# A change to a kernel

A Trainium2 kernel in raw Bass. Each change is traced through the code before it is run; then its result is given, and at the end why.

## The inputs

From the reference program:

~~~python
kernel_name = 'mk_decoder_postln_d4_seqx_r8_f91a09'
~~~

The reference program's inputs, by name, type and shape:

~~~text
x: float32 [16, 128, 256]
ctx_2048: float32 [16, 128, 256]
mask_BxS2_bk0: bool [16, 128]
L0_attn_Wq: float32 [256, 256]
L0_attn_Wk: float32 [256, 256]
L0_attn_Wv: float32 [256, 256]
L0_attn_Wo: float32 [256, 256]
L0_ffn_router_w: float32 [256, 16]
L0_ffn_router_b: float32 [16]
L0_ffn_expert_w: float32 [256, 256]
L0_ffn_expert_b: float32 [256]
L1_attn_w_qkvz: float32 [6144, 256]
L1_attn_w_ba: float32 [32, 256]
L1_attn_conv_w: float32 [4096, 4]
L1_attn_dt_bias: float32 [16]
L1_attn_A_log: float32 [16]
L1_attn_norm_weight: float32 [128]
L1_attn_w_out: float32 [256, 2048]
L1_xattn_time_decay: float32 [256]
L1_xattn_time_first: float32 [256]
L1_ffn_gate_w: float32 [16, 256]
L1_ffn_w_gate: float32 [16, 256, 176]
L1_ffn_w_up: float32 [16, 256, 176]
L1_ffn_w_down: float32 [16, 176, 256]
L1_ffn_sw_gate: float32 [256, 352]
L1_ffn_sw_up: float32 [256, 352]
L1_ffn_sw_down: float32 [352, 256]
L2_attn_wq: float32 [2048, 256]
L2_attn_wk: float32 [512, 256]
L2_attn_wv: float32 [512, 256]
L2_attn_wo: float32 [256, 2048]
L2_xattn_W_qkv: float32 [768, 256]
L2_xattn_W_o: float32 [256, 256]
L2_xattn_beta_q: float32 []
L2_xattn_beta_k: float32 []
L2_xattn_gate: float32 []
L2_xattn_log_tau: float32 []
L2_ffn_w_gate_up: float32 [1408, 256]
L2_ffn_w_down: float32 [256, 704]
L3_attn_w_qkv: float32 [256, 768]
L3_attn_b_qkv: float32 [768]
L3_attn_w_out: float32 [256, 256]
L3_attn_b_out: float32 [256]
L3_xattn_Wh: float32 [2, 128, 128]
L3_xattn_wg_w: float32 [256, 256]
L3_xattn_wo_w: float32 [256, 256]
L3_xattn_gn_gamma: float32 [256]
L3_xattn_gn_beta: float32 [256]
L3_ffn_w1: float32 [1024, 256]
L3_ffn_w2: float32 [256, 1024]
~~~

## The kernel

This version passes the check below. Parts that the changes do not touch are left out, as marked.

~~~python
from contextlib import ExitStack
import numpy as np
import concourse.bass as bass
from concourse import mybir
F32 = mybir.dt.float32
BF16 = mybir.dt.bfloat16
U32 = mybir.dt.uint32
I32 = mybir.dt.int32
U8 = mybir.dt.uint8
ALU = mybir.AluOpType
ACT = mybir.ActivationFunctionType
AX = mybir.AxisListType
B, S, D = 16, 128, 256
DC = D // 128
TOK = B * S
GROUP = 4
NEG = -1.0e30
class Shared:
    def __init__(self, nc, ctx, dram):
        self.nc, self.dram = nc, dram
        self.turn_next = True
        def sb(name, shape, dt=F32):
            return ctx.enter_context(nc.sbuf_tensor(name, shape, dt))
        self.x = sb("x_tok", [128, B, D])
        self.xT = sb("x_chan", [128, DC, TOK])
        self.mem = sb("ctx_tok", [128, B, D])
        self.memT = sb("ctx_chan", [128, DC, TOK])
        self.ident = sb("ident", [128, 128])
        self.identb = sb("identb", [128, 128], BF16)
        self.ones = sb("ones", [128, 128])
        self.stats = sb("ln_stats_buf", [128, B, 6])
# ... lines 32 to 38 stand in the diff
        self.nc, self.name, self.ctx = nc, name, ExitStack()
        self.sems = []
    def __enter__(self):
        return self
    def __exit__(self, *a):
        self.ctx.__exit__(*a)
        if a[0] is None:
            self.nc.clear_and_free_semaphores(self.sems)
            self.nc.all_engine_barrier()
    def sb(self, name, shape, dt=F32):
        return self.ctx.enter_context(self.nc.sbuf_tensor(f"{self.name}_{name}", shape, dt))
    def sem(self, name):
        self.sems.append(self.nc.alloc_semaphore(f"{self.name}_{name}"))
        return self.sems[-1]
    def sem_set(self, names):
        return {n: self.sem(n) for n in names.split()}
    def block(self):
        return self.ctx.enter_context(self.nc.Block())
# ... lines 57 to 59 left out
def pe_turn_x(pe, g, ready, turned, turned_out, first=0, stop=None):
    nc = g.nc
    for n in range(first, stop or TURNS) if g.turn_next else ():
        c, t0 = n % DC, n // DC * GROUP
        pe.wait_ge(ready, t0 + GROUP)
        if n >= 2:
            pe.wait_ge(turned_out, n - 1)
        for t in range(GROUP):
            mm = nc.tensor.transpose(g.ps[:, n % 2, t * 128:(t + 1) * 128],
                                     g.x[:, t0 + t, c * 128:(c + 1) * 128], g.ident[:])
        mm.then_inc(turned, 1)
def act_turn_x(act, g, turned, turned_out, first=0, stop=None):
    nc = g.nc
    for n in range(first, stop or TURNS) if g.turn_next else ():
        c, t0 = n % DC, n // DC * GROUP
        act.wait_ge(turned, n + 1)
        nc.scalar.activation(g.xT[:, c, t0 * 128:(t0 + GROUP) * 128], g.ps[:, n % 2, :],
                             ACT.Copy).then_inc(turned_out, 1)
# ... lines 78 to 94 left out
        nc.vector.tensor_scalar(g.x[:, t, :], g.x[:, t, :], g.moments[:, t, 0:1], g.rstd[:, t:t + 1],
                                ALU.subtract, ALU.mult).then_inc(ln_out, 1)
def act_norm(act, g, ln_mean, ln_sqrt):
# ... lines 98 to 129 stand in the diff
        block = L.block()
        @block.sync
        def _(sp):
            sp.dma_start(out.rearrange("b s d -> s b d"), g.x[:]).then_inc(stored, 16)
            sp.wait_ge(stored, 16)
HEADS, HD = 16, 16
PAIR = 2
def per_tile(L, name, shape, dt=F32):
# ... lines 138 to 140 left out
def layer0_attention(nc, g):
# ... lines 142 to 144 left out
def narrow_attention(nc, g, name, rotary):
    HALF_HEADS = HEADS // 2
    RING = 4
    with Layer(nc, name) as L:
        w = L.sb("w", [128, DC, 3 * D])
        wo = L.sb("wo", [128, DC, D])
        ropes = L.sb("ropes", [128, 2, HD // 2])
        maskb = L.sb("maskb", [128, 4, 128], BF16)
        maskf = L.sb("maskf", [128, 128])
        fill = L.sb("fill", [128, 128])
        bias = L.sb("bias", [128, 4 * D])
# ... lines 156 to 164 left out
        o = L.sb("o", [128, HEADS, HD])
        oT = L.sb("oT", [128, DC, 128])
        shifted = L.sb("shifted", [128, HEADS, 128])
# ... lines 168 to 174 stand in the diff
        tokens_back = ps[:, 6, :].rearrange("p (h e) -> p h e", e=32)
        block = L.block()
        def half_banks(h):
            return by_head(ps[:, 2 * h:2 * h + 2, :])
        def heads(t, h):
# ... lines 180 to 201 stand in the diff
            A = nc.scalar.activation
            def queries_moved(i):
                if not rotary:
                    return
                act.wait_ge(s["qk_proj"], i + 1)
                if i:
                    act.wait_ge(s["rope_products"], i)
                A(qk[:].rearrange("p h a e -> p (h a e)"), ps[:, 4, :], ACT.Copy).then_inc(s["qk_out"], 1)
            def values_moved(i):
                if not rotary:
                    return
                act.wait_ge(s["v_proj"], i + 1)
                A(vals[:, i % RING, :, 0:HD], ps[:, 5, 0:D].rearrange("p (h e) -> p h e", h=HEADS), ACT.Copy).then_inc(s["v_out"], 1)
            def packed(i):
                act.wait_ge(s["packed"], i + 1)
                A(qT[:, i % 2], ps[:, 4, :].rearrange("p (q n) -> p q n", n=128), ACT.Copy).then_inc(s["qT_out"], 1)
                A(kT[:, i % 2], ps[:, 5, :].rearrange("p (q n) -> p q n", n=128), ACT.Copy).then_inc(s["kT_out"], 1)
            def exps(i, h):
                act.wait_ge(s["shifted"], 2 * i + h + 1)
                A(heads(probs, h), heads(shifted, h), ACT.Exp, scale=HD ** -0.5).then_inc(s["exped"], 1)
            def probs_moved(i, h):
                act.wait_ge(s["probs_turned"], 2 * i + h + 1)
                A(heads(probsT, h), half_banks(h), ACT.Copy).then_inc(s["probs_out"], 1)
            def wide_moved(i):
                act.wait_ge(s["pv"], i + 1)
                A(wideT[:], ps[:, 6, :].rearrange("p (q n) -> p q n", n=128), ACT.Copy).then_inc(s["wide_out"], 1)
# ... lines 228 to 234 stand in the diff
                if i < 2:
                    packed(i)
            for i in range(B):
                if i:
                    wide_moved(i - 1)
                if i + 2 < B:
                    packed(i + 2)
# ... lines 242 to 257 left out
        def _(v):
# ... lines 259 to 261 left out
            def front(i):
                if i:
                    v.wait_ge(s["packed"], i)
                if not rotary:
                    v.wait_ge(s["qk_proj"], i + 1)
                    V.tensor_tensor(rot[:, :, 0:HD], ps[:, 4, :].rearrange("p (h e) -> p h e", e=HD),
                                    bias[:, 0:2 * D].rearrange("p (h e) -> p h e", e=HD), ALU.add).then_inc(s["roped"], 1)
                    v.wait_ge(s["v_proj"], i + 1)
                    V.tensor_tensor(vals[:, i % RING, :, 0:HD], ps[:, 5, 0:D].rearrange("p (h e) -> p h e", h=HEADS),
                                    bias[:, 2 * D:3 * D].rearrange("p (h e) -> p h e", h=HEADS), ALU.add).then_inc(s["v_out"], 1)
                    return
                v.wait_ge(s["qk_out"], i + 1)
                if i:
                    v.wait_ge(s["roped"], 2 * i)
                V.tensor_tensor(t1[:], qk[:], cs, ALU.mult)
                V.tensor_tensor(t2[:, :, 0, :], qk[:, :, 1, :], sn, ALU.mult)
                V.tensor_tensor(t2[:, :, 1, :], qk[:, :, 0, :], sn, ALU.mult).then_inc(s["rope_products"], 1)
                v.wait_ge(s["rope_products"], i + 1)
                V.tensor_tensor(rot[:, :, 0:HD // 2], t1[:, :, 0, :], t2[:, :, 0, :], ALU.subtract).then_inc(s["roped"], 1)
                V.tensor_tensor(rot[:, :, HD // 2:HD], t1[:, :, 1, :], t2[:, :, 1, :], ALU.add).then_inc(s["roped"], 1)
            def normalise(i):
                v.wait_ge(s["back"], i + 1)
                V.reciprocal(sums[:], tokens_back[:, :, HD]).then_inc(s["inverted"], 1)
                v.wait_ge(s["inverted"], i + 1)
                V.tensor_tensor(o[:].rearrange("p (q n) e -> p n q e", n=4), tokens_back[:, :, 0:HD].rearrange("p (n q) e -> p n q e", n=4),
# ... lines 287 to 294 stand in the diff
                sc, sh = half_banks(h), heads(shifted, h)
                mx = rowmax[:, h * HALF_HEADS:(h + 1) * HALF_HEADS]
                at = 2 * i + h + 1
                v.wait_ge(s["scores"], i + 1)
                if not rotary:
                    V.tensor_tensor(sh, sc, bc(fill[:], 1, HALF_HEADS), ALU.max).then_inc(s["filled"], 1)
                    v.wait_ge(s["filled"], at)
                    sc = sh
# ... lines 303 to 309 stand in the diff
            for i in range(3):
                front(i)
            for i in range(B):
                for h in range(2):
                    shift(i, h)
                if i:
                    normalise(i - 1)
# ... lines 317 to 321 left out
            normalise(B - 1)
# ... lines 323 to 326 left out
        def _(pe):
            mm_, turn = nc.tensor.matmul, nc.tensor.transpose
            def project(bank, i, n0, n1):
                for c in range(DC):
# ... lines 331 to 336 stand in the diff
            def project_v(i):
                if i:
                    pe.wait_ge(s["kT_out"], i)
                project(5, i, 2 * D, 3 * D).then_inc(s["v_proj"], 1)
            def pack(i):
                pe.wait_ge(s["roped"], (i + 1) * (2 if rotary else 1))
                pe.wait_ge(s["v_out"], i + 1)
                for n in range(8):
                    mm = turn(ps[:, 4 + n // 4, n % 4 * 128:(n % 4 + 1) * 128],
                              rot[:, 4 * n:4 * n + 4, :].rearrange("p h e -> p (h e)"), g.ident[:])
                mm.then_inc(s["packed"], 1)
            def scores(i):
                pe.wait_ge(s["qT_out"], i + 1)
                pe.wait_ge(s["kT_out"], i + 1)
# ... lines 351 to 359 left out
            def turn_probs(i, h):
                pe.wait_ge(s["exped"], 2 * i + h + 1)
                for k in range(HALF_HEADS):
                    mm = turn(half_banks(h)[:, k, :], heads(probs, h)[:, k, :], g.ident[:])
                mm.then_inc(s["probs_turned"], 1)
            def values(i, h):
                pe.wait_ge(s["probs_out"], 2 * i + h + 1)
                if i:
                    pe.wait_ge(s["normed"], i)
# ... lines 369 to 374 left out
            def turn_back(i):
                pe.wait_ge(s["wide_out"], i + 1)
                for q in range(4):
                    mm = turn(ps[:, 6, q * 128:(q + 1) * 128], wideT[:, q, :], g.ident[:])
                mm.then_inc(s["back"], 1)
            def turn_output(i):
                pe.wait_ge(s["normed"], i + 1)
                if i:
                    pe.wait_ge(s["added"], i)
                of = o[:].rearrange("p h e -> p (h e)")
                for c in range(DC):
# ... lines 386 to 402 stand in the diff
                    values(i - 1, 1)
                if i + 2 < B:
# ... lines 405 to 411 left out
                turn_probs(i, 0)
# ... lines 413 to 427 left out
def layer0_cross(nc, g):
    with Layer(nc, "l0x") as L:
# ... lines 430 to 433 left out
        probs = L.sb("probs", [128, B, 128])
# ... lines 435 to 438 left out
        s = L.sem_set("loaded scores chain exped probs_turned probs_out read added "
                      "ln_stats ln_mean ln_sqrt ln_out x_turned x_turned_out")
        ps = g.ps
        block = L.block()
        @block.sync
        def _(sp):
            m = g.dram["mask"].rearrange("(a b) k -> a (b k)", a=1)
            sp.dma_start(valid8[:].rearrange("p b k -> p (b k)"), m.broadcast_to([128, B * 128])).then_inc(s["loaded"], 16)
        @block.tensor
        def _(pe):
# ... lines 449 to 455 left out
            for i in range(B):
                mm = nc.tensor.transpose(ps[:, 2 + i // 4, i % 4 * 128:(i % 4 + 1) * 128], probs[:, i, :], g.ident[:])
                if i % 4 == 3:
                    mm.then_inc(s["probs_turned"], 1)
            for i in range(B):
# ... lines 461 to 466 left out
                nc.tensor.matmul(ps[:, bank, i % 2 * 256:(i % 2 + 1) * 256], probsT[:, i, :],
                                 g.mem[:, i, :], start=True, stop=True).then_inc(s["read"], 1)
            pe_turn_x(pe, g, s["ln_out"], s["x_turned"], s["x_turned_out"])
        @block.vector
        def _(v):
# ... lines 472 to 486 left out
            nc.vector.tensor_reduce(rsum[:], probs[:], AX.X, ALU.add).then_inc(s["chain"], 1)
# ... lines 488 to 500 left out
        def _(act):
            act.wait_ge(s["chain"], 7)
            nc.scalar.activation(probs[:], sc[:], ACT.Exp, scale=D ** -0.5).then_inc(s["exped"], 1)
            for n in range(4):
                act.wait_ge(s["probs_turned"], n + 1)
                nc.scalar.activation(probsT[:, 4 * n:4 * n + 4, :], ps[:, 2 + n, :].rearrange("p (b n) -> p b n", b=4),
                                     ACT.Copy).then_inc(s["probs_out"], 1)
            act_norm(act, g, s["ln_mean"], s["ln_sqrt"])
            act_turn_x(act, g, s["x_turned"], s["x_turned_out"])
ROUTED = 16
CHOSEN = TOK // ROUTED
def layer0_ffn(nc, g):
    with Layer(nc, "l0f") as L:
# ... lines 514 to 525 left out
        s = L.sem_set("loaded logits chain exped score_turned score_out gated weights wt_out expert expert_out "
                      "added ln_stats ln_mean ln_sqrt ln_out x_turned x_turned_out")
        ps = g.ps
        block = L.block()
        @block.sync
        def _(sp):
            sp.dma_start(rw[:], g.dram["L0_ffn_router_w"].rearrange("(c p) n -> p c n", p=128)).then_inc(s["loaded"], 16)
            sp.dma_start(rb[:], g.dram["L0_ffn_router_b"].broadcast_to([128, ROUTED])).then_inc(s["loaded"], 16)
            sp.dma_start(ew[:], g.dram["L0_ffn_expert_w"].rearrange("(c p) n -> p c n", p=128)).then_inc(s["loaded"], 16)
            sp.dma_start(eb[:], g.dram["L0_ffn_expert_b"]).then_inc(s["loaded"], 16)
# ... lines 536 to 599 left out
        def _(act):
            act.wait_ge(s["chain"], 3)
            nc.scalar.activation(lg[:], lg[:], ACT.Exp).then_inc(s["exped"], 1)
            act.wait_ge(s["score_turned"], 1)
            nc.scalar.activation(score[:], ps[0:ROUTED, 4:8, :].rearrange("p a n -> p (a n)"), ACT.Copy).then_inc(s["score_out"], 1)
            for n in range(B // 2):
                act.wait_ge(s["expert"], n + 1)
                nc.scalar.activation(y[:, 2 * n:2 * n + 2, :], ps[:, n % 2, :].rearrange("p (t n) -> p t n", t=2), ACT.Copy).then_inc(s["expert_out"], 1)
            act_norm(act, g, s["ln_mean"], s["ln_sqrt"])
            act_turn_x(act, g, s["x_turned"], s["x_turned_out"])
KH, VH = 8, 16
# ... lines 611 to 617 left out
def layer1_delta(nc, g):
    with Layer(nc, "l1a") as L:
        wp = L.sb("wp", [128, DC, 512])
        wz = L.sb("wz", [128, DC, 256])
        wo = L.sb("wo", [128, 2, D])
# ... lines 623 to 635 left out
        turned = g.mem[:, 12, :].rearrange("p (a n) -> p a n", a=2)
# ... lines 637 to 652 left out
        s = L.sem_set(
# ... lines 654 to 661 left out
        block = L.block()
# ... lines 663 to 673 left out
        def heads(t, half):
            return t[:, half * HALF:(half + 1) * HALF, :]
# ... lines 676 to 687 left out
        def _(sp):
# ... lines 689 to 692 left out
            for n, name in enumerate(("l1a_dt", "l1a_alog")):
                sp.dma_start(gates[:, n, :], d[name].broadcast_to([128, VH])).then_inc(s["loaded"], 16)
            for t, name in ((outer, "outer_blocks"), (fold, "fold_ident")):
                sp.dma_start(t[:], d[name]).then_inc(s["rest_loaded"], 16)
            sp.dma_start(floor.rearrange("p (k n) -> p k n", n=S), bc(d["diagonal_floor"], 1, HALF)).then_inc(s["rest_loaded"], 16)
            sp.dma_start(nw[:], d["l1a_nw"]).then_inc(s["rest_loaded"], 16)
            sp.dma_start(wz[:].rearrange("p c n -> p (c n)"), d["l1a_wz"][0]).then_inc(s["wz_loaded"], 16)
            sp.dma_start(wo[:].rearrange("p h n -> p (h n)"), d["l1a_wo"][0]).then_inc(s["wo_loaded"], 16)
            sp.wait_ge(s["rows_begun"], 1)
            for h in range(2):
                sp.dma_start(rows_mem[:, h], turned[:, h, :]).then_inc(s["rows_out"], 16)
# ... lines 704 to 715 left out
            sp.wait_ge(s["zeroed"], 3)
            for i in range(ROUNDS):
# ... lines 718 to 750 left out
                if i % 2 == 0 and i:
                    sp.wait_ge(s["out"], 2 * i)
                    sp.dma_start(wo[:].rearrange("p h n -> p (h n)"), d["l1a_wo"][k]).then_inc(s["wo_loaded"], 16)
                if i + 1 < ROUNDS:
                    spread_norms(i + 1)
# ... lines 756 to 763 stand in the diff
            P = nc.gpsimd
            def square_keys(i):
                if i:
# ... lines 767 to 769 left out
            def scale_out(k):
                pool.wait_ge(s["wo_loaded"], 16 * k + 16)
                P.tensor_scalar(wo[:], wo[:], nw[:, 0:1], -1.0, ALU.mult, ALU.mult).then_inc(s["wo_scaled"], 1)
# ... lines 773 to 776 left out
            P.memset(y[:, 0:PITCH:BLK + 1], 1.0).then_inc(s["zeroed"], 1)
            square_keys(0)
            P.memset(x0[:], 0.0).then_inc(s["zeroed"], 1)
            P.memset(xT0[:], 0.0).then_inc(s["zeroed"], 1)
            pool.wait_ge(s["rest_loaded"], 16 * 4)
            scale_out(0)
            for i in range(ROUNDS):
                for h in range(2):
# ... lines 785 to 787 left out
                    P.tensor_tensor(heads(al, h), heads(aT, h), bc(outer[:], 1, HALF), ALU.mult).then_inc(s["al_made"], 1)
# ... lines 789 to 793 left out
        def _(pe):
# ... lines 795 to 879 left out
            def round_(i):
# ... lines 881 to 897 left out
                if more:
                    pe.wait_ge(s["wp_loaded"], 16 * ((i + 1) // 2) + 16)
                    for u in range(2):
                        pe.wait_ge(s["v_out"], 2 * i + u + 1)
                        project(i + 1, u)
                if i:
                    for h in range(2):
                        pe.wait_ge(s["normed"], 2 * i - 1 + h)
                        if more:
                            pe.wait_ge(s["tap"], 4 * i + 5 + h)
                        else:
                            pe.wait_ge(s["v_out"], 2 * i + h + 1)
# ... lines 910 to 991 left out
            pe.wait_ge(s["x_turned_out"], TURNS // 2)
            for h in range(2):
                pe.wait_ge(s["normed"], 2 * ROUNDS - 1 + h)
# ... lines 995 to 1130 left out
        def _(v):
# ... lines 1132 to 1178 left out
            def normalise(i, u):
                v.wait_ge(s["norm_in"], 16 * i + 16)
                V.scalar_tensor_tensor(conv[:, u, :], conv[:, u, :], (1.0, 128 ** -0.5)[u], sq[:, u, :], ALU.mult,
                                       ALU.mult).then_inc(s["kq_normed"], 1)
# ... lines 1183 to 1261 left out
                V.tensor_tensor(heads(go, h), heads(go, h), bc(rs[:, HALF * h:HALF * h + HALF], 2, 128), ALU.mult).then_inc(s["normed"], 1)
# ... lines 1263 to 1265 left out
                V.tensor_tensor(t, unit(h).rearrange("p (b n) -> p b n", n=D), t, ALU.add).then_inc(s["added"], 1)
# ... lines 1267 to 1361 left out
        block = L.block()
        @block.sync
        def _(sp):
            sp.dma_start(tf[:], g.dram["L1_xattn_time_first"]).then_inc(s["loaded"], 16)
            sp.dma_start(td[:], g.dram["L1_xattn_time_decay"]).then_inc(s["loaded"], 16)
        @block.gpsimd
        def _(pool):
            for c in range(DC):
                pool.wait_ge(s["args"], 3 * c + 3)
                nc.gpsimd.tensor_tensor(prev[:], prev[:], a[:], ALU.subtract).then_inc(s["prev_shifted"], 1)
                pool.wait_ge(s["weights"], 4 * c + 3)
                nc.gpsimd.tensor_tensor(qv[:], q[:], g.memT[:, c, :], ALU.mult).then_inc(s["qv_made"], 1)
        @block.tensor
        def _(pe):
            for n in range(DC * QUADS):
                pe.wait_ge(s["y_done"], n // QUADS + 1)
                if n >= QUADS:
                    pe.wait_ge(s["added"], n - QUADS + 1)
                for j in range(GROUP):
                    t = n % QUADS * GROUP + j
                    mm = nc.tensor.transpose(ps[:, 2 + n % QUADS, j * 128:(j + 1) * 128],
                                             y[:, t * 128:(t + 1) * 128], g.ident[:])
                mm.then_inc(s["y_turned"], 1)
            pe_turn_x(pe, g, s["ln_out"], s["x_turned"], s["x_turned_out"])
        @block.scalar
        def _(act):
            act.wait_ge(s["loaded"], 32)
            nc.scalar.activation(td[:], td[:], ACT.Exp).then_inc(s["exped"], 1)
            for c in range(DC):
                act.wait_ge(s["args"], 3 * c + 2)
                nc.scalar.activation(decay[:], decay[:], ACT.Exp).then_inc(s["weights"], 1)
                nc.scalar.activation(fresh[:], fresh[:], ACT.Exp).then_inc(s["weights"], 1)
                act.wait_ge(s["args"], 3 * c + 3)
                nc.scalar.activation(q[:], q[:], ACT.Exp).then_inc(s["weights"], 1)
                act.wait_ge(s["prev_shifted"], c + 1)
                nc.scalar.activation(prev[:], prev[:], ACT.Exp).then_inc(s["weights"], 1)
            act_norm(act, g, s["ln_mean"], s["ln_sqrt"])
            act_turn_x(act, g, s["x_turned"], s["x_turned_out"])
# ... lines 1400 to 1444 left out
                V.tensor_tensor(x4, x4, ps[:, 2 + n % QUADS, :].rearrange("p (t e) -> p t e", t=GROUP), ALU.add).then_inc(s["added"], 1)
# ... lines 1446 to 1463 left out
        which = L.sb("which", [128, B, 8], U32)
# ... lines 1465 to 1468 left out
        before = L.sb("before", [128, B, EXPERTS])
# ... lines 1470 to 1490 left out
        block = L.block()
# ... lines 1492 to 1512 left out
        def _(pool):
            nc.gpsimd.memset(y[:], 0.0).then_inc(s["zeroed"], 1)
            pool.wait_ge(s["zeroed"], 1)
            pool.dma_start(rows_in.rearrange("(e p) n -> p e n", p=128), y[:]).then_inc(s["zeros_put"], 16)
            pool.wait_ge(s["zeros_put"], 16)
            pool.wait_ge(s["routed"], 2)
            for t in range(B):
                for k in range(TOP):
                    nc.gpsimd.indirect_dma_start(rows_in, bass.IndirectOffsetOnAxis(put[:, k, t:t + 1], 0), g.x[:, t, :], None,
                                                 bounds_check=SLOTS - 1, oob_is_err=False).then_inc(s["scattered"], 16)
            pool.wait_ge(s["stored"], 16)
            for t in range(B):
                if t >= 2:
                    pool.wait_ge(s["combined"], t - 1)
                for k in range(TOP):
                    nc.gpsimd.indirect_dma_start(back[:, t % 2, k, :], None, rows_out, bass.IndirectOffsetOnAxis(get[:, k, t:t + 1], 0),
                                                 bounds_check=SLOTS - 1, oob_is_err=False).then_inc(s[("gathered_even", "gathered_odd")[t % 2]], 16)
# ... lines 1530 to 1725 left out
KV = 4
def layer2_attention(nc, g):
    with Layer(nc, "l2a") as L:
# ... lines 1729 to 1731 left out
        wo = L.sb("wo", [128, HEADS, D])
        maskf = L.sb("maskf", [128, 128])
# ... lines 1734 to 1738 left out
        ready = L.sb("ready", [128, KV, 128])
# ... lines 1740 to 1742 left out
        probs = L.sb("probs", [128, HEADS, 128])
        probsT = L.sb("probsT", [128, HEADS, 128])
        rowmax = L.sb("rowmax", [128, HEADS])
        s = L.sem_set("loaded w_loaded mask_made staged queries keys values q_out k_out v_out vals_moved scores maxed "
# ... lines 1747 to 1749 left out
        HALF_HEADS = HEADS // 2
        SHARE = HEADS // KV
        block = L.block()
        def half_banks(h):
            return by_head(ps[:, 2 * h:2 * h + 2, :])
        def next_banks(h):
            return by_head(ps[:, 4 + 2 * h:6 + 2 * h, :])
        def heads(t, h):
            return t[:, h * HALF_HEADS:(h + 1) * HALF_HEADS, :]
# ... lines 1759 to 1764 left out
        def _(sp):
            d = g.dram
            sp.dma_start(wk[:], d["l2a_wk"].rearrange("(c p) (h n) -> p c h n", p=128, h=KV)).then_inc(s["loaded"], 16)
            sp.dma_start(wv[:], d["l2a_wv"].rearrange("(c p) n -> p c n", p=128)).then_inc(s["loaded"], 16)
            sp.dma_start(maskf[:], d["window"]).then_inc(s["loaded"], 16)
            sp.dma_start(wq[:], d["l2a_wq"].rearrange("(c p) (h n) -> p c h n", p=128, h=HEADS)).then_inc(s["w_loaded"], 16)
            sp.dma_start(wo[:], d["l2a_wo"].rearrange("(h p) n -> p h n", p=128)).then_inc(s["w_loaded"], 16)
        @block.scalar
        def _(act):
            A = nc.scalar.activation
            def stage(i):
                A(xi[:], g.xT[:, :, bass.ts(i, 128)], ACT.Copy).then_inc(s["staged"], 1)
            def kv_out(i):
# ... lines 1778 to 1782 left out
                A(ready[:], ps[:, 5, :].rearrange("p (h n) -> p h n", h=KV), ACT.Copy).then_inc(s["v_out"], 1)
            def queries_out(i, h):
                act.wait_ge(s["queries"], i * 2 + (h + 1))
                A(heads(qT, h), next_banks(h), ACT.Copy).then_inc(s["q_out"], 1)
            def exps(i, h):
                act.wait_ge(s["shifted"], i * 2 + (h + 1))
                A(heads(probs, h), heads(shifted, h), ACT.Exp, scale=128 ** -0.5).then_inc(s["exped"], 1)
            def step(i, first, last):
# ... lines 1791 to 1796 left out
                for h in range(2):
                    act.wait_ge(s["probs_turned"], i * 2 + (h + 1))
                    A(heads(probsT, h), half_banks(h), ACT.Copy).then_inc(s["probs_out"], 1)
                    if not last:
                        queries_out(i + 1, h)
                for h in range(2):
                    act.wait_ge(s["pv"], i * 2 + (h + 1))
                    A(heads(oT, h), half_banks(h), ACT.Copy).then_inc(s["o_out"], 1)
# ... lines 1805 to 1812 left out
        def _(v):
            V = nc.vector
            def shift(i, h):
                mx = rowmax[:, h * HALF_HEADS:(h + 1) * HALF_HEADS]
                v.wait_ge(s["scores"], i * 2 + (h + 1))
                V.tensor_reduce(mx, half_banks(h), AX.X, ALU.max).then_inc(s["maxed"], 1)
                v.wait_ge(s["maxed"], i * 2 + (h + 1))
                V.tensor_tensor(heads(shifted, h), half_banks(h), bc(mx, 2, 128), ALU.subtract).then_inc(s["shifted"], 1)
            def normalise(i, h):
                rs = rsum[:, h * HALF_HEADS:(h + 1) * HALF_HEADS]
                v.wait_ge(s["exped"], i * 2 + (h + 1))
                V.tensor_reduce(rs, heads(probs, h), AX.X, ALU.add).then_inc(s["summed"], 1)
                v.wait_ge(s["summed"], i * 2 + (h + 1))
                V.tensor_scalar(rs, rs, 1e-9, None, ALU.max).then_inc(s["rs"], 1)
                v.wait_ge(s["rs"], i * 4 + (2 * h + 1))
                V.reciprocal(rs, rs).then_inc(s["rs"], 1)
                v.wait_ge(s["rs"], i * 4 + (2 * h + 2))
                V.tensor_tensor(heads(probs, h), heads(probs, h), bc(rs, 2, 128), ALU.mult).then_inc(s["normed"], 1)
            def add(i):
                v.wait_ge(s["out"], i + 1)
                V.tensor_tensor(g.x[:, i, :], ps[:, 6, 0:D], g.x[:, i, :], ALU.add).then_inc(s["added"], 1)
                dve_stats(v, g, i, (s["added"], i + 1), s["ln_stats"])
            def step(i, first, last):
                if not first:
                    v.wait_ge(s["pv"], i * 2)
                v.wait_ge(s["v_out"], i + 1)
# ... lines 1839 to 1848 stand in the diff
            add(B - 1)
            v.wait_ge(s["added"], B)
            dve_norm(v, g, s["ln_stats"], s["ln_mean"], s["ln_sqrt"], s["ln_out"], have_stats=True)
        @block.tensor
        def _(pe):
            mm_, turn = nc.tensor.matmul, nc.tensor.transpose
            def project_kv(i):
                for h in range(KV):
                    for c in range(DC):
                        mm = mm_(ps[:, 4, h * 128:(h + 1) * 128], wk[:, c, h, :], g.xT[:, c, bass.ts(i, 128)], start=c == 0, stop=c == 1)
# ... lines 1859 to 1863 left out
            def project_q(i, h):
                for k in range(HALF_HEADS):
                    for c in range(DC):
                        mm = mm_(next_banks(h)[:, k, :], wq[:, c, h * HALF_HEADS + k, :], g.xT[:, c, bass.ts(i, 128)], start=c == 0, stop=c == 1)
                mm.then_inc(s["queries"], 1)
            def scores(i, h):
                pe.wait_ge(s["k_out"], i + 1)
                pe.wait_ge(s["q_out"], i * 2 + (h + 1))
                for q in (2 * h, 2 * h + 1):
                    mm_(ps[:, q, :], g.identb[:], maskb[:].rearrange("p h n -> p (h n)"), start=True, stop=False)
# ... lines 1874 to 1879 stand in the diff
                    mm = mm_(ps[:, 6, 0:D], oT[:, h, :], wo[:, h, :], start=h == 0, stop=h == HEADS - 1)
                mm.then_inc(s["out"], 1)
            def step(i, first, last):
# ... lines 1883 to 1889 left out
                if not first:
                    output(i - 1)
                if not last:
# ... lines 1893 to 1907 stand in the diff
                    for k in range(h * HALF_HEADS, (h + 1) * HALF_HEADS):
                        mm = mm_(half_banks(h)[:, k % HALF_HEADS, :], vals[:, k // SHARE, :], probsT[:, k, :], start=True, stop=True)
                    mm.then_inc(s["pv"], 1)
            pe.wait_ge(s["loaded"], 48)
            pe.wait_ge(s["mask_made"], 1)
            project_kv(0)
            pe.wait_ge(s["k_out"], 1)
            pe.wait_ge(s["v_out"], 1)
            pe.wait_ge(s["w_loaded"], 32)
# ... lines 1917 to 1922 stand in the diff
def layer2_cross(nc, g):
    with Layer(nc, "l2x") as L:
        wq = L.sb("wq", [128, DC, D])
        wo = L.sb("wo", [128, DC, D])
# ... lines 1927 to 1929 left out
        qT = L.sb("qT", [128, DC, TOK])
# ... lines 1931 to 1933 left out
        probs = L.sb("probs", [128, B, 128])
# ... lines 1935 to 1938 left out
        s = L.sem_set("loaded queries q_out scores chain kept exped knobs_exp probs_turned probs_out read "
# ... lines 1940 to 1942 left out
        block = L.block()
        @block.sync
        def _(sp):
            d = g.dram
            sp.dma_start(wq[:], d["l2x_wq"].rearrange("(c p) n -> p c n", p=128)).then_inc(s["loaded"], 16)
            sp.dma_start(wo[:], d["l2x_wo"].rearrange("(c p) n -> p c n", p=128)).then_inc(s["loaded"], 16)
            sp.dma_start(knobs[:], d["l2x_knobs"].broadcast_to([128, 4])).then_inc(s["loaded"], 16)
        @block.tensor
        def _(pe):
# ... lines 1952 to 1969 left out
            mm.then_inc(s["probs_turned"], 1)
# ... lines 1971 to 1990 left out
        def _(act):
# ... lines 1992 to 1999 left out
            nc.scalar.activation(probs[:], sc[:], ACT.Exp).then_inc(s["exped"], 1)
            act.wait_ge(s["probs_turned"], 1)
# ... lines 2002 to 2008 left out
        def _(v):
# ... lines 2010 to 2040 left out
            V.tensor_tensor(probs[:], probs[:], keep[:], ALU.mult).then_inc(s["kept"], 1)
# ... lines 2042 to 2056 left out
def quantised_ffn(nc, g, name, inner, halves):
# ... lines 2058 to 2062 left out
    with Layer(nc, name) as L:
# ... lines 2064 to 2091 left out
        s = L.sem_set("loaded const chain diag_made rows rows_out wq xq_done turned turned_out pair_scales up gu_done act_done "
# ... lines 2093 to 2097 left out
        block = L.block()
# ... lines 2099 to 2117 left out
        def _(sp):
            sp.dma_start(w1[:], g.dram[f"{name}_w1"].rearrange("(k p) n -> p k n", p=128)).then_inc(s["loaded"], 16)
            sp.dma_start(w2[:], g.dram[f"{name}_w2"].rearrange("(k p) n -> p k n", p=128)).then_inc(s["loaded"], 16)
        @block.gpsimd
        def _(pool):
            P = nc.gpsimd
            P.memset(unround[:], -ROUND).then_inc(s["const"], 1)
            for t in range(PAIR):
                P.memset(back[t][:], 0.0).then_inc(s["added"], 1)
            with pool.Fori(0, B // PAIR) as j:
                for t in range(PAIR):
                    pool.wait_ge(s["back_made"], j * PAIR + (t + 1 + PAIR))
                    P.tensor_tensor(g.x[:, bass.ds(j * PAIR + t, 1), :], g.x[:, bass.ds(j * PAIR + t, 1), :], back[t][:].unsqueeze(1), ALU.add).then_inc(s["added"], 1)
        @block.tensor
        def _(pe):
# ... lines 2133 to 2139 left out
            for n, (what, c, k0, k1) in enumerate(turns):
                if n >= 4:
                    pe.wait_ge(s["turned_out"], n - 3)
                for k in range(k0, k1):
                    mm = nc.tensor.transpose(bits[4 + n % 4][0:rows_of(what, k), (k - k0) * 128:(k - k0 + 1) * 128], source(what, c, k), g.identb[:])
                mm.then_inc(s["turned"], 1)
            pe.wait_ge(s["turned_out"], len(turns))
# ... lines 2147 to 2175 left out
        def _(act):
# ... lines 2177 to 2182 left out
            for n, (what, c, k0, k1) in enumerate(turns):
                act.wait_ge(s["turned"], n + 1)
                A(target(what, c, k0, k1), bits[4 + n % 4][0:rows_of(what, k0), 0:(k1 - k0) * 128].rearrange("p (k n) -> p k n", n=128),
                  ACT.Copy).then_inc(s["turned_out"], 1)
            curve = ACT.Gelu_apprx_tanh if ternary else ACT.Silu
            A(g.scratch[:], g.ones[:, 0:1], curve)
            def step(j, last):
# ... lines 2190 to 2192 left out
                for t in range(PAIR):
                    act.wait_ge(s["h_scaled"], j * PAIR + (t + 1))
                    A(hq[t][:], h[t][:], ACT.Identity, bias=unround[:, 0:1]).then_inc(s["hq_done"], 1)
# ... lines 2196 to 2206 left out
        def _(v):
# ... lines 2208 to 2231 left out
            V.tensor_tensor(diag[:, C1:, :], bc(g.ident[:], 1, DC), bc(sc2[:], 2, 128), ALU.mult).then_inc(s["diag_made"], 1)
# ... lines 2233 to 2272 left out
def layer3_retention(nc, g):
    with Layer(nc, "l3x") as L:
        wh = L.sb("wh", [128, RH, 128])
        wg = L.sb("wg", [128, DC, D])
        wo = L.sb("wo", [128, DC, D])
# ... lines 2278 to 2287 left out
        s = L.sem_set("loaded proj proj_out vals_made vals_out scores chain read read_out gn gn_sqrt gate "
                      "gated o_turned o_turned_out out added ln_stats ln_mean ln_sqrt ln_out x_turned x_turned_out")
        ps = g.ps
        block = L.block()
        PROJ = [(kT, g.memT, h, t) for h in range(RH) for t in range(4)] + [(qT, g.xT, h, t) for h in range(RH) for t in range(4)]
        @block.sync
        def _(sp):
            d = g.dram
            sp.dma_start(wh[:], d["l3x_wh"].rearrange("h p n -> p h n")).then_inc(s["loaded"], 16)
            sp.dma_start(wg[:], d["l3x_wg"].rearrange("(c p) n -> p c n", p=128)).then_inc(s["loaded"], 16)
            sp.dma_start(wo[:], d["l3x_wo"].rearrange("(c p) n -> p c n", p=128)).then_inc(s["loaded"], 16)
            sp.dma_start(decay[:], d["retention_decay"]).then_inc(s["loaded"], 16)
            for n, name in enumerate(("l3x_gamma", "l3x_beta")):
                sp.dma_start(gb[:, n, :], d[name].broadcast_to([128, D])).then_inc(s["loaded"], 16)
# ... lines 2302 to 2414 left out
                V.tensor_tensor(g.x[:, i, :], ps[:, 2 + i // 2 % 2, i % 2 * D:(i % 2 + 1) * D], g.x[:, i, :], ALU.add).then_inc(s["added"], 1)
                dve_stats(v, g, i, (s["added"], i + 1), s["ln_stats"])
            v.wait_ge(s["added"], B)
            dve_norm(v, g, s["ln_stats"], s["ln_mean"], s["ln_sqrt"], s["ln_out"], have_stats=True)
SUBLAYERS = [layer0_attention, layer0_cross, layer0_ffn, layer1_delta, layer1_wkv, layer1_moe, layer2_attention, layer2_cross, layer2_ffn, layer3_attention, layer3_retention, layer3_ffn]
TOKEN_MAJOR = [layer2_ffn, layer3_ffn]
# ... lines 2421 to 2427 stand in the diff
        store_out(nc, g, out)
def decay_masks():
    gam = (1.0 - 2.0 ** (-5.0 - np.arange(RH))).astype(np.float32)
    pos = np.arange(S, dtype=np.float32)
    expo = pos[None, :] - pos[:, None]
    d = np.where(expo[None] <= 0, gam[:, None, None] ** expo[None], 0.0)
    d = d / np.sqrt(d.sum(-1))[:, None, :] / np.sqrt(128.0)
    return d.transpose(2, 0, 1).astype(np.float32)
def shape_constants():
# ... lines 2437 to 2444 left out
    c["iota16"] = np.broadcast_to(np.arange(EXPERTS, dtype=np.float32), (128, EXPERTS))
    c["earlier"] = (pos[:, None] < pos[None, :]).astype(np.float32)
    q, k = pos[:, None], pos[None, :]
    c["window"] = np.where((k <= q) & ((k < 4) | (k >= q - 31)), 0.0, NEG).astype(np.float32)
    c["retention_decay"] = decay_masks()
    c["diagonal_floor"] = np.where(q == k, 0.0, NEG).astype(np.float32)
    c["outer_blocks"] = (q // BLK < k // BLK).astype(np.float32)
    c["fold_ident"] = np.tile(np.eye(64, dtype=np.float32), (2, 1))
    ahead = pos[None, :] > pos[:, None]
# ... lines 2454 to 2463 stand in the diff
        t[n] = a[n].reshape(1, -1)
    for n in ("L0_ffn_router_w", "L0_ffn_expert_w"):
        t[n] = a[n]
    for n in ("L1_xattn_time_first", "L1_xattn_time_decay"):
        t[n] = a[n].reshape(DC, 128).T
    t["l2a_wq"], t["l2a_wk"], t["l2a_wv"], t["l2a_wo"] = (a[f"L2_attn_{n}"].T for n in ("wq", "wk", "wv", "wo"))
    t["l2x_wq"] = a["L2_xattn_W_qkv"][:D].T
    t["l2x_wo"] = a["L2_xattn_W_o"].T
    t["l2x_knobs"] = np.stack([a[f"L2_xattn_{n}"] for n in ("beta_q", "beta_k", "gate", "log_tau")]).reshape(1, 4)
# ... lines 2473 to 2476 left out
    heads = a["L1_attn_w_qkvz"].reshape(KH, 6, 128, D)
# ... lines 2478 to 2490 left out
def kernel(**inputs):
# ... lines 2492 to 2496 left out
    arrays, dram = {}, {}
    for name, a in {**layouts(inputs), **shape_constants()}.items():
# ... lines 2499 to 2501 left out
        dram[name] = nc.dram_tensor(f"in_{name}_dram", a.shape, dt, kind="ExternalInput").ap()
# ... lines 2503 to 2506 left out
~~~

## The check

Each version is built for the chip and then run in the instruction-level simulator with its race detector on. The run must end, and the outputs must be finite and agree with the reference within bounds. A version can fail by a data race, a semaphore race, a deadlock, NaN or inf, wrong values, a read of memory that it has not written, or a refusal by the build. The simulator fills memory that was never written with NaN and refuses most reads of bytes that still belong to an earlier tile. The race detector takes semaphore waits and drains, with what follows from them, as order. Queue order serves between TensorE's matmuls and transposes, except in the row-tile case below; on another engine it does not order a compute instruction's write after an earlier compute instruction's read, whatever the distance. It also counts as data races, when nothing orders them, two engines on one PSUM bank and 32-partition quadrant, reads included; two matmuls from different row tiles of one tiling mode into one bank and quadrant; and two Pool instructions in which different Q7 cores both read or both write the same 16 partitions, the cores being counted from each operand's start partition. A wait on an engine's compute instruction covers its earlier compute instructions. Most reads of SBUF or PSUM bytes last written under another tensor's name are refused, padding included.

## Change 1, to the kernel above

~~~diff
--- before.py
+++ after.py
@@ -32,7 +32,6 @@
         self.moments = sb("ln_moments_buf", [128, B, 2])
         self.rstd = sb("ln_rstd_buf", [128, B])
         self.scratch = sb("ln_scratch", [128, 1])
-        self.ctx_loaded = nc.alloc_semaphore("ctx_loaded")
         self.ps = ctx.enter_context(nc.psum_tensor("banks", [128, 8, 512], F32))
 class Layer:
     def __init__(self, nc, name):
@@ -98,32 +97,6 @@
     g.nc.scalar.activation(g.scratch[:], g.ones[:, 0:1], ACT.Sqrt)
     act.wait_ge(ln_mean, B + 1)
     g.nc.scalar.activation(g.rstd[:], g.rstd[:], ACT.Sqrt).then_inc(ln_sqrt, 1)
-def load_shared(nc, g, wait_context):
-    with Layer(nc, "load") as L:
-        x_loaded, made, ready = L.sem("x_loaded"), L.sem("made"), L.sem("ready")
-        turned, turned_out = L.sem("x_turned"), L.sem("x_turned_out")
-        block = L.block()
-        @block.sync
-        def _(sp):
-            sp.dma_start(g.x[:], g.dram["x"].rearrange("b s d -> s b d")).then_inc(x_loaded, 16)
-            sp.dma_start(g.ident[:], g.dram["ident"]).then_inc(x_loaded, 16)
-            sp.dma_start(g.mem[:], g.dram["ctx"].rearrange("b s d -> s b d")).then_inc(g.ctx_loaded, 16)
-            sp.dma_start(g.memT[:], g.dram["ctxT"].rearrange("(c p) t -> p c t", p=128)).then_inc(g.ctx_loaded, 16)
-            if wait_context:
-                sp.wait_ge(g.ctx_loaded, 32)
-        @block.gpsimd
-        def _(pool):
-            nc.gpsimd.memset(g.ones[:], 1.0).then_inc(made, 1)
-        @block.vector
-        def _(v):
-            v.wait_ge(x_loaded, 32)
-            nc.vector.tensor_copy(g.identb[:], g.ident[:]).then_inc(ready, B)
-        @block.tensor
-        def _(pe):
-            pe_turn_x(pe, g, ready, turned, turned_out)
-        @block.scalar
-        def _(act):
-            act_turn_x(act, g, turned, turned_out)
 def store_out(nc, g, out):
     with Layer(nc, "store") as L:
         stored = L.sem("stored")
@@ -168,7 +141,7 @@
         probs = L.sb("probs", [128, HEADS, 128])
         probsT = L.sb("probsT", [128, HEADS, 128])
         rowmax = L.sb("rowmax", [128, HEADS])
-        s = L.sem_set("loaded zeroed ones_made mask_made biased qk_proj v_proj qk_out v_out rope_products roped packed qT_out kT_out "
+        s = L.sem_set("loaded w_loaded wo_loaded xT0_loaded xT1_loaded xT2_loaded xT3_loaded x_loaded ctx_loaded zeroed ones_made mask_made biased qk_proj v_proj qk_out v_out rope_products roped packed qT_out kT_out "
                       "scores filled maxed shifted exped probs_turned probs_out pv wide_out back inverted normed "
                       "o_turned o_out out added ln_stats ln_mean ln_sqrt ln_out x_turned x_turned_out")
         ps = g.ps
@@ -180,22 +153,36 @@
             return t[:, h * HALF_HEADS:(h + 1) * HALF_HEADS, :]
         @block.sync
         def _(sp):
-            sp.dma_start(w[:], g.dram[f"{name}_w"].rearrange("(c p) n -> p c n", p=128)).then_inc(s["loaded"], 16)
-            sp.dma_start(wo[:], g.dram[f"{name}_wo"].rearrange("(c p) n -> p c n", p=128)).then_inc(s["loaded"], 16)
-            sp.dma_start(maskf[:], g.dram["causal"]).then_inc(s["loaded"], 16)
+            d = g.dram
+            def load_channels(n):
+                sp.dma_start(g.xT[:, :, n * 512:(n + 1) * 512], d["xT"][n].rearrange("p (c t) -> p c t", c=DC)).then_inc(s[f"xT{n}_loaded"], 16)
             if rotary:
-                sp.dma_start(ropes[:], g.dram["ropes"]).then_inc(s["loaded"], 16)
-                sp.wait_ge(g.ctx_loaded, 32)
+                load_channels(0)
+            sp.dma_start(w[:].rearrange("p c n -> p (c n)"), d[f"{name}_w"]).then_inc(s["w_loaded"], 16)
+            if rotary:
+                sp.dma_start(g.ident[:], d["ident"]).then_inc(s["loaded"], 16)
+                sp.dma_start(ropes[:], d["ropes"]).then_inc(s["loaded"], 16)
             else:
-                sp.dma_start(bias[:], g.dram["l3a_bias"].broadcast_to([128, 4 * D])).then_inc(s["loaded"], 16)
-                sp.dma_start(fill[:], g.dram["causal_fill"]).then_inc(s["loaded"], 16)
-        loads = 16 * (4 if rotary else 5)
+                sp.dma_start(bias[:], d["l3a_bias"].broadcast_to([128, 4 * D])).then_inc(s["loaded"], 16)
+                sp.dma_start(fill[:], d["causal_fill"]).then_inc(s["loaded"], 16)
+            sp.dma_start(maskf[:], d["causal"]).then_inc(s["loaded"], 16)
+            if rotary:
+                for n in range(1, B // 4):
+                    load_channels(n)
+            sp.dma_start(wo[:].rearrange("p c n -> p (c n)"), d[f"{name}_wo"]).then_inc(s["wo_loaded"], 16)
+            if rotary:
+                sp.dma_start(g.x[:].rearrange("p b d -> p (b d)"), d["x"]).then_inc(s["x_loaded"], 16)
+                sp.dma_start(g.mem[:].rearrange("p b d -> p (b d)"), d["ctx"]).then_inc(s["ctx_loaded"], 16)
+                sp.dma_start(g.memT[:].rearrange("p c t -> p (c t)"), d["ctxT"]).then_inc(s["ctx_loaded"], 16)
+                sp.wait_ge(s["ctx_loaded"], 32)
         @block.gpsimd
         def _(pool):
             nc.gpsimd.memset(rot[:], 0.0).then_inc(s["zeroed"], 1)
             nc.gpsimd.memset(vals[:], 1.0).then_inc(s["ones_made"], 1)
-            if not rotary:
-                pool.wait_ge(s["loaded"], loads)
+            if rotary:
+                nc.gpsimd.memset(g.ones[:], 1.0).then_inc(s["ones_made"], 1)
+            else:
+                pool.wait_ge(s["loaded"], 48)
                 nc.gpsimd.tensor_tensor(g.x[:], g.x[:], bc(bias[:, 3 * D:], 1, B), ALU.add).then_inc(s["biased"], 1)
         @block.scalar
         def _(act):
@@ -228,7 +215,7 @@
             def output_moved(i):
                 act.wait_ge(s["o_turned"], i + 1)
                 A(oT[:], ps[:, 7, 0:D].rearrange("p (c n) -> p c n", c=DC), ACT.Copy).then_inc(s["o_out"], 1)
-            act.wait_ge(s["ones_made"], 1)
+            act.wait_ge(s["ones_made"], 2 if rotary else 1)
             for i in range(3):
                 queries_moved(i)
                 values_moved(i)
@@ -287,8 +274,11 @@
                                 bc(sums[:].rearrange("p (n q) -> p n q", n=4), 3, HD), ALU.mult).then_inc(s["normed"], 1)
             def add(i):
                 v.wait_ge(s["out"], i + 1)
-                if not rotary and i == 0:
-                    v.wait_ge(s["biased"], 1)
+                if i == 0:
+                    if rotary:
+                        v.wait_ge(s["x_loaded"], 16)
+                    else:
+                        v.wait_ge(s["biased"], 1)
                 V.tensor_tensor(g.x[:, i, :], ps[:, 7, D:2 * D], g.x[:, i, :], ALU.add).then_inc(s["added"], 1)
                 dve_stats(v, g, i, (s["added"], i + 1), s["ln_stats"])
             def shift(i, h):
@@ -303,7 +293,9 @@
                 V.tensor_reduce(mx, sc, AX.X, ALU.max).then_inc(s["maxed"], 1)
                 v.wait_ge(s["maxed"], at)
                 V.tensor_tensor(sh, sc, bc(mx, 2, 128), ALU.subtract).then_inc(s["shifted"], 1)
-            v.wait_ge(s["loaded"], loads)
+            v.wait_ge(s["loaded"], 48)
+            if rotary:
+                V.tensor_copy(g.identb[:], g.ident[:]).then_inc(s["mask_made"], 1)
             V.tensor_copy(maskb[:], bc(maskf[:], 1, 4)).then_inc(s["mask_made"], 1)
             v.wait_ge(s["zeroed"], 1)
             v.wait_ge(s["ones_made"], 1)
@@ -331,6 +323,8 @@
                     mm = mm_(ps[:, bank, 0:n1 - n0], g.xT[:, c, i * S:(i + 1) * S], w[:, c, n0:n1], start=c == 0, stop=c == 1)
                 return mm
             def project_qk(i):
+                if rotary and i % 4 == 0:
+                    pe.wait_ge(s[f"xT{i // 4}_loaded"], 16)
                 if i:
                     pe.wait_ge(s["qT_out"], i)
                 project(4, i, 0, 2 * D).then_inc(s["qk_proj"], 1)
@@ -386,17 +380,21 @@
                     mm = turn(ps[:, 7, c * 128:(c + 1) * 128], of[:, c * 128:(c + 1) * 128], g.ident[:])
                 mm.then_inc(s["o_turned"], 1)
             def output(i):
+                if i == 0:
+                    pe.wait_ge(s["wo_loaded"], 16)
                 pe.wait_ge(s["o_out"], i + 1)
                 for c in range(DC):
                     mm = mm_(ps[:, 7, D:2 * D], oT[:, c, :], wo[:, c, :], start=c == 0, stop=c == 1)
                 mm.then_inc(s["out"], 1)
-            pe.wait_ge(s["loaded"], loads)
+            pe.wait_ge(s["w_loaded"], 16)
             for i in range(3):
                 project_qk(i)
                 project_v(i)
+                if i == 0:
+                    pe.wait_ge(s["loaded"], 48)
                 if i < 2:
                     pack(i)
-            pe.wait_ge(s["mask_made"], 1)
+            pe.wait_ge(s["mask_made"], 2 if rotary else 1)
             scores(0)
             for i in range(B):
                 if i:
@@ -756,8 +754,8 @@
             sp.wait_ge(s["e_made"], 2 * ROUNDS)
             sp.wait_ge(s["v_turned"], 2 * ROUNDS)
             sp.wait_ge(s["products"], 2 * ROUNDS)
-            sp.dma_start(g.mem[:], d["ctx"].rearrange("b s d -> s b d")).then_inc(s["restored"], 16)
-            sp.dma_start(g.memT[:], d["ctxT"].rearrange("(c p) t -> p c t", p=128)).then_inc(s["restored"], 16)
+            sp.dma_start(g.mem[:].rearrange("p b d -> p (b d)"), d["ctx"]).then_inc(s["restored"], 16)
+            sp.dma_start(g.memT[:].rearrange("p c t -> p (c t)"), d["ctxT"]).then_inc(s["restored"], 16)
             sp.wait_ge(s["restored"], 32)
         @block.gpsimd
         def _(pool):
@@ -1839,10 +1837,10 @@
                 V.tensor_copy(vals[:], ready[:]).then_inc(s["vals_moved"], 1)
                 for h in range(2):
                     shift(i, h)
+                for h in range(2):
+                    normalise(i, h)
                 if not first:
                     add(i - 1)
-                for h in range(2):
-                    normalise(i, h)
             v.wait_ge(s["loaded"], 48)
             V.tensor_copy(maskb[:], bc(maskf[:], 1, 4)).then_inc(s["mask_made"], 1)
             tiles(v, step)
@@ -1874,6 +1872,11 @@
                     for k in range(4):
                         mm = mm_(ps[:, q, k * 128:(k + 1) * 128], qT[:, 4 * q + k, :], kT[:, (4 * q + k) // SHARE, :], start=False, stop=k == 3)
                 mm.then_inc(s["scores"], 1)
+            def turn_probs(i, h):
+                pe.wait_ge(s["normed"], i * 2 + (h + 1))
+                for k in range(HALF_HEADS):
+                    mm = turn(half_banks(h)[:, k, :], heads(probs, h)[:, k, :], g.ident[:])
+                mm.then_inc(s["probs_turned"], 1)
             def output(i):
                 pe.wait_ge(s["o_out"], i * 2 + 2)
                 for h in range(HEADS):
@@ -1893,15 +1896,12 @@
                     pe.wait_ge(s["k_out"], i + 2)
                     pe.wait_ge(s["v_out"], i + 2)
                     project_q(i + 1, 0)
-                for h in range(2):
-                    pe.wait_ge(s["normed"], i * 2 + (h + 1))
-                    for k in range(HALF_HEADS):
-                        mm = turn(half_banks(h)[:, k, :], heads(probs, h)[:, k, :], g.ident[:])
-                    mm.then_inc(s["probs_turned"], 1)
+                turn_probs(i, 0)
                 if not last:
                     if not first:
                         pe.wait_ge(s["added"], i)
                     project_q(i + 1, 1)
+                turn_probs(i, 1)
                 for h in range(2):
                     pe.wait_ge(s["vals_moved"], i + 1)
                     pe.wait_ge(s["probs_out"], i * 2 + (h + 1))
@@ -1917,6 +1917,7 @@
             for h in range(2):
                 project_q(0, h)
             tiles(pe, step)
+            pe.wait_ge(s["added"], B - 1)
             output(B - 1)
             pe_turn_x(pe, g, s["ln_out"], s["x_turned"], s["x_turned_out"])
 CLIP = 54
@@ -2421,7 +2422,6 @@
 def build_decoder(nc, dram, out, sublayers):
     with ExitStack() as ctx:
         g = Shared(nc, ctx, dram)
-        load_shared(nc, g, wait_context=sublayers[0] is not layer0_attention)
         for n, sublayer in enumerate(sublayers):
             g.turn_next = n + 1 < len(sublayers) and sublayers[n + 1] not in TOKEN_MAJOR
             sublayer(nc, g)
@@ -2454,10 +2454,15 @@
     c["causal_fill"] = np.where(ahead, -10000.0 * HD ** 0.5, -3.0e38).astype(np.float32)
     return c
 def layouts(a):
-    t = {"x": a["x"], "ctx": a["ctx_2048"], "ctxT": a["ctx_2048"].reshape(TOK, D).T}
-    t["l0a_w"] = np.concatenate([a[f"L0_attn_{n}"].T for n in ("Wq", "Wk", "Wv")], 1)
-    t["l0a_wo"] = a["L0_attn_Wo"].T
-    t["l3a_w"], t["l3a_wo"] = a["L3_attn_w_qkv"], a["L3_attn_w_out"]
+    def by_partition(m):
+        return m.reshape(DC, 128, -1).transpose(1, 0, 2).reshape(128, -1)
+    x, ctx = a["x"], a["ctx_2048"]
+    t = {"x": x.transpose(1, 0, 2).reshape(S, -1), "ctx": ctx.transpose(1, 0, 2).reshape(S, -1)}
+    t["ctxT"] = by_partition(ctx.reshape(TOK, D).T)
+    t["xT"] = np.stack([by_partition(x[4 * n:4 * n + 4].reshape(4 * S, D).T) for n in range(B // 4)])
+    t["l0a_w"] = by_partition(np.concatenate([a[f"L0_attn_{n}"].T for n in ("Wq", "Wk", "Wv")], 1))
+    t["l0a_wo"] = by_partition(a["L0_attn_Wo"].T)
+    t["l3a_w"], t["l3a_wo"] = by_partition(a["L3_attn_w_qkv"]), by_partition(a["L3_attn_w_out"])
     t["l3a_bias"] = np.concatenate([a["L3_attn_b_qkv"], a["L3_attn_b_out"]]).reshape(1, -1)
     t["mask"] = a["mask_BxS2_bk0"]
     for n in ("L0_ffn_router_b", "L0_ffn_expert_b"):
~~~

### Trace

1. Hunks in order.
 - `Shared` loses `g.ctx_loaded`.
 - `load_shared` goes. It loaded `g.x`, `g.ident`, `g.mem` and `g.memT`, set `g.ones` and `g.identb`, and turned x into `g.xT`.
 - `narrow_attention` gains nine semaphores: `w_loaded`, `wo_loaded`, four `xT*_loaded`, `x_loaded`, `ctx_loaded` and the like. Its sync program is rewritten, and Pool sets `g.ones` when rotary.
 - The Scalar wait becomes 2. `add(0)` waits for x. Vector writes `identb`. PE gets separate waits.
 - The `layer1_delta` restore of `g.mem` and `g.memT` takes flat views.
 - In `layer2_attention`, Vector's `add(i - 1)` moves behind `normalise`, PE's `turn_probs` is split around `project_q(i + 1, 1)`, and a wait on `added` precedes the last `output`.
 - `build_decoder` drops the call, and `layouts` repacks x, ctx, ctxT, xT and the weights.

2. Do the repacked shapes match their tiles? `by_partition` on a [256, N] array gives (2,128,N), then (128,2,N), then [128, 2N], so partition p holds channel c*128+p at column c*N. For `w`, N is 768 and the tile flattens to 1536. For `wo`, N is 256 and the width is 512. For `ctxT`, N is 2048 and the width is 4096, equal to `g.memT` as `p (c t)`. For `xT`, `x[4n:4n+4].reshape(512, 256).T` is [256, 512], giving [128, 1024] per n and [4, 128, 1024] stacked. The load goes to `g.xT[:, :, n * 512:(n + 1) * 512]`, which is [128, 2, 512] against `"p (c t) -> p c t"`. Token 512n+t is tile 4n+t//128, which is what `g.xT[:, c, i * S:(i + 1) * S]` expects. x and ctx become [128, 16*256], matching `p (b d)`. The restore hunk uses the same flat views on `d["ctx"]` and `d["ctxT"]`. Values and sizes agree.

3. Who now writes each shared buffer before its first read? `g.xT`: PE waits `xT{i // 4}_loaded` at i = 0, 4, 8, 12 inside `project_qk`. The first calls printed are i = 0, 1, 2, and tile 0 waits on `xT0`. The calls for i = 3 and up are in left-out lines; each multiple of four has its own wait when called, and in the printed calls `project_v(i)` follows `project_qk(i)`. `w` has `pe.wait_ge(s["w_loaded"], 16)` ahead of everything.

4. `g.ident`: the "loaded" semaphore gets ident, ropes and maskf in the rotary case, 48 in all. In the other case it gets bias, fill and maskf, also 48. PE waits 48 after `project_v(0)` and before `pack(0)`, the first transpose. Vector waits 48 before copying `identb`, `maskb` and reading ropes. Pool waits 48 before reading bias. The Trainium skill's DMA page warns that an intermediate semaphore value says nothing about which bytes landed; every waiter here asks for the full total of the three loads.

5. `wo` is read first in `output(0)`, behind `wo_loaded` at 16. PE is in order, so later outputs are covered too. `g.x`: its first touch in the rotary layer is `add(0)`, which waits `x_loaded` 16; the next toucher is the same engine or PE behind `ln_out`. In layer 3 the old `biased` wait remains. `g.mem` and `g.memT` are waited by sync at `ctx_loaded` 32 before the block closes, and no printed line of this layer reads them.

6. Can the doubled counters be met by the wrong increment? `ones_made` rises first by the `vals` memset and then by the `g.ones` memset, both on Pool, whose queue is FIFO. Vector waits 1, which is the `vals` memset; Scalar waits 2, covering `g.ones` before `act_norm` reads it. `mask_made` rises by the `identb` copy and then the `maskb` copy, both on Vector; PE waits 2 in the rotary case, and 1 in layer 3 where only `maskb` increments. The two Pool memsets write different tensors with matching partition starts. No ambiguity arises.

7. Could the new front stall? Sync issues all its loads with no wait before the final `ctx_loaded`. Pool has no wait when rotary. Scalar waits on Pool only, then on PE's `qk_proj`. PE needs w and xT0, then ident. Vector needs the loads and Pool. None of these depends on a later one, so the start runs through.

8. At the end of the layer, `act_turn_x` writes `g.xT` over DMA-written bytes. It waits `turned`, which PE raises after having waited all four xT loads and finished its projections. That write is ordered. Each new semaphore that a load raises is waited for in full before the clear. The unused xT semaphores of layer 3 are never raised.

9. Layer 2, deadlock question, middle trip i = 5. Vector runs `shift(5, 0..1)`, then `normalise(5, 0..1)` on `exped` 11 and 12, then `add(4)` on `out` 5. PE runs `output(4)`, `project_q(6, 0)`, `turn_probs(5, 0)` on `normed` 11, the wait `added` 5, `project_q(6, 1)`, then `turn_probs(5, 1)` on `normed` 12. `added` 5 needs `out` 5, which PE already issued, and normalise(5, 1), which needs only Scalar's exps. Scalar takes `probs_turned` 11, `queries` 13, `probs_turned` 12, `queries` 14; PE issues them in the order queries 13, turned 11, queries 14, turned 12. Scalar waits for turned 11 and finds queries 13 done; it then needs turned 12, which follows queries 14. No cycle in the printed lines.

10. Bank 6 in the same trip: `output(4)` writes it, `add(4)` reads it, `project_q(6, 1)` writes banks 6 and 7 only after `added` 5. So PE and Vector do not meet there. At i = 0 there is no earlier output, so skipping the wait is sound. In trip 15 the `not last` branch is skipped, and `normed` no longer implies `add(14)` was done. Does the final `output(15)` overwrite bank 6 while `add(14)` reads? `pe.wait_ge(s["added"], B - 1)` is 15, and `add(14)` raises exactly the fifteenth.

11. Other banks: `turn_probs(i, 1)` writes banks 2 and 3, last read by `shift(i, 1)`, which precedes `normed`. Scalar meanwhile reads banks 0 and 1, or 4 and 5. `values` into `half_banks(h)` waits `probs_out` 2i+h+1, so Scalar's read is over. `qT` half 1 is rewritten after `queries` 2i+4, raised by PE after scores(i) had read it if scores stand in the left-out lines 1883-1889, as the earlier position in the step implies; those lines are unchanged.

12. Other consequences of moving `add`: `shifted`, `rsum` and `probs` are not touched by it, and `dve_stats` still waits on `added` i+1. `probs` is rewritten by exps(i+1) only after Scalar waited both `probs_turned` of trip i.

13. Remaining doubt: unseen lines might still name `g.ctx_loaded` or use `d["x"]` in the old shape; none printed does.

14. Weighing: no fault was found in printed lines. The riskiest new access is `output(B - 1)` into bank 6 beside `add(B - 2)`, closed by the wait on `added` at B - 1; next is PE reading `g.xT` straight from DMA, closed by the per-chunk waits. The forecast is a pass.

Verdict before the run: it passes the check (chance of passing: 88 in 100).

### Result

The version passed the check. It also gave the right result on a Trainium2 chip.

## Why change 1 passed

A near version failed with a semaphore race:

~~~text
SemaphoreRace: PE (I-1026) waits for semaphore $103 l0a_xT_loaded >= 32, which can be met by SP (I-57) (incremented it to 32) and also by SP (I-59) (incremented it to 64): on hardware the wait may pass after either.
~~~

From that version to this one:

~~~diff
--- before.py
+++ after.py
@@ -142,5 +142,5 @@
         probsT = L.sb("probsT", [128, HEADS, 128])
         rowmax = L.sb("rowmax", [128, HEADS])
-        s = L.sem_set("loaded w_loaded wo_loaded xT_loaded x_loaded ctx_loaded zeroed ones_made mask_made biased qk_proj v_proj qk_out v_out rope_products roped packed qT_out kT_out "
+        s = L.sem_set("loaded w_loaded wo_loaded xT0_loaded xT1_loaded xT2_loaded xT3_loaded x_loaded ctx_loaded zeroed ones_made mask_made biased qk_proj v_proj qk_out v_out rope_products roped packed qT_out kT_out "
                       "scores filled maxed shifted exped probs_turned probs_out pv wide_out back inverted normed "
                       "o_turned o_out out added ln_stats ln_mean ln_sqrt ln_out x_turned x_turned_out")
@@ -156,5 +156,5 @@
             d = g.dram
             def load_channels(n):
-                sp.dma_start(g.xT[:, :, n * 512:(n + 1) * 512], d["xT"][n].rearrange("p (c t) -> p c t", c=DC)).then_inc(s["xT_loaded"], 16)
+                sp.dma_start(g.xT[:, :, n * 512:(n + 1) * 512], d["xT"][n].rearrange("p (c t) -> p c t", c=DC)).then_inc(s[f"xT{n}_loaded"], 16)
             if rotary:
                 load_channels(0)
@@ -325,5 +325,5 @@
             def project_qk(i):
                 if rotary and i % 4 == 0:
-                    pe.wait_ge(s["xT_loaded"], 16 * (i // 4) + 16)
+                    pe.wait_ge(s[f"xT{i // 4}_loaded"], 16)
                 if i:
                     pe.wait_ge(s["qT_out"], i)
~~~

The easiest place to break was PE reading `g.xT` while its four chunk loads are still in flight. Sync issues `load_channels(0)` and later chunks 1 to 3 without waiting between them. PE must know that one particular chunk has landed.

This version gives each chunk its own counter, `.then_inc(s[f"xT{n}_loaded"], 16)`, and PE waits `s[f"xT{i // 4}_loaded"], 16` at tiles 0, 4, 8 and 12. Only one load can satisfy each wait.

The near version put all four loads on `xT_loaded` and waited `16 * (i // 4) + 16`. At i = 4 that is 32, the value in the message. I-57, which brought it to 32, is likely chunk 1, and I-59, at 64, likely chunk 3. The rule against a wait that different increments can meet comes from the check's message. The Trainium skill's DMA page agrees: DMAs on one queue need not complete in order, and a later DMA's engine increments can fill the count while an earlier one still has data missing.

`loaded` (48) and `ctx_loaded` (32) do share a counter among loads, but their waits ask for the full total, which no subset reaches. No run of the near version on a chip is shown.

The trace in hindsight. Steps 3 and 8, summed up in step 14 as "the per-chunk waits", decided the place that mattered. Step 4 stated the governing warning, that an intermediate semaphore value does not tell which bytes landed, but applied it only to `loaded`; no step asked why the chunks need four counters. Step 14 ranked bank 6 first and `g.xT` second, while the near version broke at `g.xT`.

Step 1 is false in "gains nine semaphores": `w_loaded`, `wo_loaded`, four for xT, `x_loaded` and `ctx_loaded` make eight.

Step 3's later projections and step 11's place of `scores` rested on left-out lines. The passing run settles these for the simulator, and step 13's doubt about a leftover `g.ctx_loaded` for the build.

To carry over. When a change splits one load into several DMAs that stay in flight together and a consumer waits for them one by one, check that each has its own semaphore; a shared counter is sound where the wait asks for the full total, or where each increment that the wait does not count is ordered after the wait or after the increments that it counts.
